# A change to a kernel

A Trainium2 kernel in raw Bass. Each change is traced through the code before it is run; then its result is given, and at the end why.

## The reference

~~~python
import numpy as np
import jax
import jax.numpy as jnp
def _softmax(x, axis=-1):
    return jax.nn.softmax(x, axis=axis)
def _gelu(x):
    return jax.nn.gelu(x, approximate=True)
def _silu(x):
    return jax.nn.silu(x)
def _sigmoid(x):
    return jax.nn.sigmoid(x)
def _layernorm(x, axis=-1, eps=1e-05):
    m = jnp.mean(x, axis=axis, keepdims=True)
    v = jnp.var(x, axis=axis, keepdims=True)
    return (x - m) / jnp.sqrt(v + eps)
def _scatter_add(tgt, idx, src, axis=0):
    return tgt.at[idx].add(src)
def _segment_sum(src, seg, n):
    return jax.ops.segment_sum(src, seg, n)
kernel_name = 'mk_adj_resnorm_d1_adj_r2_fc2b85'
def setup_inputs(seed: int=0):
    np.random.seed(seed)
    _w = jnp.asarray
    def _rec_inputs():
        import jax
        import jax.numpy as jnp
        _gk = jax.random.key(seed)
        x = -0.000929 + 1 * jax.random.normal(jax.random.fold_in(_gk, 1), (8192, 128), jnp.float32)
        _a = jax.random.bernoulli(jax.random.fold_in(_gk, 2), 0.000488281, (8192, 8192))
        _a = jnp.logical_or(_a, jnp.eye(8192, dtype=bool))
        _af = _a.astype(jnp.float32)
        _af = _af * jax.random.uniform(jax.random.fold_in(_gk, 3), (8192, 8192), jnp.float32, 0.05, 1)
        adj = _af
        return (x, adj)
    x, adj = _rec_inputs()
    def _L0_gnn_setup():
        import jax, jax.numpy as jnp
        import numpy as np
        N, D = (4096, 128)
        key = jax.random.key(seed)
        k1, k2 = jax.random.split(key)
        h = jax.random.normal(k1, (N, D), dtype=jnp.float32)
        adj = jax.random.uniform(k2, (N, N), dtype=jnp.float32)
        I = jnp.eye(N, dtype=jnp.float32)
        lambda_ = jnp.array(1.0, dtype=jnp.float32)
        return {'h': h, 'adj': adj, 'I': I, 'lambda_': lambda_}
    _L0_gnn_all = _L0_gnn_setup()
    _L0_gnn_in = {k: v for k, v in _L0_gnn_all.items() if k in ('lambda_',)}
    del _L0_gnn_all
    return {'x': x, 'adj': adj, 'L0_gnn_lambda_': _L0_gnn_in['lambda_']}
def reference(x, adj, L0_gnn_lambda_):
    import jax
    import jax.numpy as jnp
    def _L0_gnn_ref(h, adj, I, lambda_):
        import jax, jax.numpy as jnp
        import numpy as np
        N, D = (4096, 128)
        lambda_max = 1.0 + jax.nn.relu(lambda_)
        alpha = (2.0 * lambda_max - 2.0) / lambda_max
        beta = 2.0 / lambda_max
        Ak = alpha * I + beta * adj
        row_sum = Ak.sum(axis=1)
        d_inv_sqrt = jnp.power(row_sum, -0.5)
        d_inv_sqrt = jnp.where(jnp.isinf(d_inv_sqrt), 0.0, d_inv_sqrt)
        A = d_inv_sqrt[:, None] * Ak * d_inv_sqrt[None, :]
        return A @ h
    eye = jnp.eye(8192, dtype=adj.dtype)
    x = _layernorm(x + _L0_gnn_ref(x, adj, eye, L0_gnn_lambda_), axis=-1)
    return x
_drawn_inputs = setup_inputs
def setup_inputs(seed=0):
    import zlib
    import numpy as np
    out = dict(_drawn_inputs(seed))
    spreads = {}
    factors = {}
    for name, (base, spread) in spreads.items():
        noise = np.random.default_rng([zlib.crc32(name.encode()), seed]).standard_normal(out[name].shape)
        drawn = base * np.exp(spread * noise) if base else spread * noise
        out[name] = jnp.asarray(drawn.astype(out[name].dtype))
    for name, factor in factors.items():
        out[name] = (out[name] * factor).astype(out[name].dtype)
    return out
~~~

## The kernel

This version passes the check below.

~~~python
from contextlib import ExitStack
import concourse.bass as bass
from concourse import mybir
ALU = mybir.AluOpType
ACT = mybir.ActivationFunctionType
AXIS = mybir.AxisListType
F32 = mybir.dt.float32
F32R = mybir.dt.float32r
P = 128
K = 4
W = P * K
D = 128
HALF = 2 * W
EPS = 1e-5
SLOTS = 17
BAND = 4
HELD_MAX = 12
LEAD = 4
BANKS = 3
LAG = 2
HI_BUFS = 4
SPLIT_FROM = 3
EPI_SLOTS = 5
Y_BUFS = 4
RESIDENT = 4
TURN_LAG = 2
STATS_LAG = 4
NORM_LAG = 9
LOAD_US = 2.49
FLAT_FROM = 11
WIDE_FROM = 11
WIDE_SLOTS = 2
def due_step(r, c, np_):
    if c == np_ - 5:
        return np_ - 4 + r % 2
    if c == np_ - 4 and r < 4:
        return np_ - 2
    return c if c < np_ - 4 else np_ - 1
class Block:
    def __init__(self, r, c, flat=False):
        self.r, self.c, self.flat = r, c, flat
        self.sum_no = self.flat_no = self.piece = None
        self.opens = False
        self.m = None
        self.halves = []
        self.slot = self.round = None
        self.after_sum = self.after_flat = self.after_product = None
class Item:
    def __init__(self, r, blocks):
        self.r, self.blocks = r, blocks
        self.g = self.bank = self.resident = None
class Step:
    def __init__(self, t, np_, kept, places):
        self.t = t
        row = t + 1
        self.ups = [Block(row, c, (row, c) not in places) for c in range(np_ - 1, t, -1)] if row < np_ else []
        self.flats = [b for b in self.ups if b.flat]
        for j, b in enumerate(self.flats):
            b.piece = j
        self.sums = [b for b in self.ups if not b.flat]
        if self.sums:
            self.sums[0].opens = True
        self.ups = self.flats + self.sums
        held, below, again = [], [], []
        for r in range(row if t >= 0 else 0):
            due = [c for c in range(r, t + 1) if (c if (r, c) in kept else due_step(r, c, np_)) == t]
            if due:
                item = Item(r, [kept.get((r, c)) or Block(r, c) for c in due])
                (held if due == [t] and (r, t) in kept else again).append(item)
        if t >= 0:
            below = [Item(r, [Block(r, t)]) for r in range(row, np_)]
        if row == np_:
            again.sort(key=lambda x: (x.r < np_ - RESIDENT - 2, x.r))
        self.held, self.below, self.again = held, below, again
        self.items = held + below + again
        self.order = self.arrange()
    def arrange(self):
        ups = [("sum", b) for b in self.ups]
        held = [("mul", x) for x in self.held]
        rest = [("mul", x) for x in self.below + self.again]
        order = []
        if self.below and ups:
            order += [ups.pop(0), rest.pop(0)]
        lead = min(LEAD - 1, len(ups))
        while lead or held:
            if lead:
                order.append(ups.pop(0))
                lead -= 1
            if held:
                order.append(held.pop(0))
        while ups:
            if rest:
                order.append(rest.pop(0))
            order.append(ups.pop(0))
        order += rest
        if not self.ups:
            return order
        row = self.t + 1
        at = max(i for i, e in enumerate(order) if e[0] == "sum") + 1
        if self.below:
            at = max(at, 4)
        out, todo = order[:at] + [("fold", row)], ["rows", "scale", "ready"]
        for e in order[at:]:
            out.append(e)
            if e[0] == "mul" and todo:
                out.append((todo.pop(0), row))
        return out + [(k, row) for k in todo]
class Plan:
    def __init__(self, np_):
        self.np_ = np_
        kept = {}
        places = self.choose(np_)
        self.steps = []
        for t in range(-1, np_):
            st = Step(t, np_, kept, places)
            self.steps.append(st)
            for b in st.sums:
                kept[(b.r, b.c)] = b
        self.number()
        self.place()
    def choose(self, np_):
        held = set()
        load = [0] * (np_ + 1)
        for d in range(np_):
            for r in range(min(np_ - d, FLAT_FROM)):
                span = range(r, r + d + 1)
                if d < BAND or all(load[s] < HELD_MAX for s in span):
                    held.add((r, r + d))
                    for s in span:
                        load[s] += 1
        return held
    def split_quota(self, st):
        if st.t < SPLIT_FROM:
            return 0
        gathers = sum(x.r < self.np_ - RESIDENT for x in st.items)
        products = sum(len(x.blocks) for x in st.items)
        loads = len(st.ups) + sum(b.sum_no is None for x in st.items for b in x.blocks)
        vector = 0.6 * gathers + 2.44 * len(st.sums) + (6.2 if st.ups else 2.4 * self.np_)
        tensor = 3.41 * products + (1 if st.ups else 0.64 * self.np_)
        even = int((0.97 * tensor - vector) / 1.43)
        if st.t < self.np_ // 2:
            even = min(even, int((tensor - LOAD_US * loads + 4) / 0.31))
        return max(0, min(2 * products, even))
    def number(self):
        self.products, self.sums, self.flats, self.halves, self.loads = [], [], [], [], []
        self.split_end, self.plain_end = {}, {}
        self.at, self.release = {}, {}
        self.last_lower = {}
        self.gathers, self.half_step = [], []
        pos = 0
        for st in self.steps:
            quota = self.split_quota(st)
            oldest = st.t if st.ups else st.t - 1
            forced = [b for x in st.items for b in x.blocks if b.c < oldest]
            free = sum(len(x.blocks) for x in st.items) - len(forced)
            quota, done = max(0, min(quota - 2 * len(forced), 2 * free)), 0
            for kind, e in st.order:
                pos += 1
                if kind == "sum":
                    if e.flat:
                        e.flat_no = len(self.flats)
                        self.flats.append(e)
                    else:
                        e.sum_no = len(self.sums)
                        self.sums.append(e)
                    self.loads.append(e)
                    self.at[e] = self.release[e] = pos
                elif kind == "mul":
                    if e.r >= self.np_ - RESIDENT:
                        e.resident = e.r - (self.np_ - RESIDENT)
                    else:
                        e.g = len(self.gathers)
                        self.gathers.append(e)
                        e.bank = e.g % BANKS
                    for b in e.blocks:
                        b.m = len(self.products)
                        self.products.append(b)
                        if b.c < oldest:
                            split = 2
                        else:
                            done += 1
                            split = done * quota // free - (done - 1) * quota // free
                        for h in range(2 - split, 2):
                            b.halves.append((h, len(self.halves)))
                            self.halves.append(2 * b.m + h + 1)
                            self.half_step.append(st.t)
                        if split:
                            self.split_end[b.c] = 2 * b.m + 2
                        if split < 2:
                            self.plain_end[b.c] = 2 * b.m + 2
                        if b not in self.at:
                            self.loads.append(b)
                            self.at[b] = pos
                        self.release[b] = pos
                        if b.c == b.r - 1:
                            self.last_lower[b.r] = e
        self.wide_half = next(n for n, v in enumerate(self.half_step) if v >= WIDE_FROM)
        last = {}
        self.hi_user = []
        for n in range(len(self.halves)):
            self.hi_user.append(last.get(self.hi_buf(n)))
            last[self.hi_buf(n)] = n
        final = self.steps[-1]
        rotating = [x for x in final.items if x.g is not None]
        self.first_final = rotating[0].g
        for i, x in enumerate(rotating):
            x.bank = i % (BANKS - 1)
    def hi_buf(self, n):
        return n % HI_BUFS if n < self.wide_half else (n - self.wide_half) % (HI_BUFS + 2 * WIDE_SLOTS)
    def bank_free(self, x):
        if x.g >= self.first_final:
            return max(self.first_final, x.g - (BANKS - 2))
        return x.g - (BANKS - 1)
    def place(self):
        last = [None] * SLOTS
        rounds = [0] * SLOTS
        free = set(range(SLOTS))
        self.epi = self.wide = None
        wide = {b for st in self.steps if st.t >= WIDE_FROM for x in st.items for b in x.blocks}
        late = {b for st in self.steps[-2:] for x in st.items for b in x.blocks}
        def freed(s):
            return self.release[last[s]] if last[s] else 0
        for b in self.loads:
            if self.epi is None and b in late and b.sum_no is None:
                self.epi = sorted(free, key=freed)[:EPI_SLOTS]
                self.epi_before = [last[s] for s in self.epi]
                free -= set(self.epi)
            if self.wide is None and b in wide:
                self.wide = sorted(free, key=freed)[:WIDE_SLOTS]
                self.wide_before = [last[s] for s in self.wide]
                free -= set(self.wide)
            s = min(free, key=freed)
            assert freed(s) < self.at[b]
            if last[s]:
                if last[s].m is not None:
                    b.after_product = 2 * last[s].m + 2
                elif last[s].flat:
                    b.after_flat = last[s].flat_no + 1
                else:
                    b.after_sum = last[s].sum_no + 1
            rounds[s] += 1
            b.slot, b.round = s, rounds[s]
            last[s] = b
def flat_parts(j, n):
    run, parts = n * W, []
    lo, end = j * K * W, (j + 1) * K * W
    while lo < end:
        k = lo // run
        hi = min((k + 1) * run, end)
        parts.append((k, lo // (K * W) - k * run // (K * W), lo - j * K * W, hi - j * K * W))
        lo = hi
    return parts
def gnn_resnorm(nc, x, adj, flat, lam, out):
    N = x.shape[0]
    NP = N // W
    LAST = NP - 1
    plan = Plan(NP)
    flat_of = {st.t + 1: len(st.flats) for st in plan.steps}
    flat_from = {r: sum(flat_of[q] for q in range(r)) for r in flat_of}
    PARTS = max((p[1] + 1 for r, n in flat_of.items() for j in range(n) for p in flat_parts(j, n)), default=1)
    held_sums = {st.t + 1: len(st.sums) for st in plan.steps}
    sums_to = {st.t + 1: sum(len(v.sums) for v in plan.steps if v.t <= st.t) for st in plan.steps}
    final = plan.steps[-1]
    final_items = [e for _, e in final.order]
    final_blocks = [(e, b) for e, x in enumerate(final_items) for b in x.blocks]
    ends = {e: q for q, (e, _) in enumerate(final_blocks)}
    first_resident = NP - RESIDENT
    adj_rows = adj.rearrange("c r p f -> (c r p) f")
    x_rows = x.rearrange("(r p k) d -> (r p) (k d)", p=P, k=K)
    out_rows = out.rearrange("(r p k) d -> (r p) (k d)", p=P, k=K)
    with ExitStack() as ctx:
        def sb(name, shape, dtype=F32):
            return ctx.enter_context(nc.sbuf_tensor(name, shape, dtype))
        def ps(name, shape):
            return ctx.enter_context(nc.psum_tensor(name, shape, F32))
        def sem(name):
            return ctx.enter_context(nc.semaphore(name))
        acc = sb("acc", [P, first_resident * W])
        part = sb("part", [P, HALF])
        xin = sb("xin", [P, W])
        y = sb("y", [P, 2, W])
        y_hi = sb("y_hi", [P, Y_BUFS, W], F32R)
        y_lo = sb("y_lo", [P, Y_BUFS, W], F32R)
        hi = sb("hi", [P, HI_BUFS, HALF], F32R)
        neg_half = sb("neg_half", [P, K])
        neg_one = sb("neg_one", [P, K])
        eps = sb("eps", [P, K])
        ident = sb("ident", [P, P])
        lam_sb = sb("lam_sb", [P, 1])
        coef = sb("coef", [P, 8])
        alpha, beta = coef[:, 4:5], coef[:, 3:4]
        rs = sb("rs", [P, 5, K])
        flat_sum = sb("flat_sum", [P, NP, K, PARTS])
        flat_all = sb("flat_all", [P, K])
        row_all = sb("row_all", [P, K])
        base = sb("base", [P, K])
        d_all = sb("d_all", [P, NP * K])
        own = sb("own", [P, NP * K])
        nbr = sb("nbr", [P, NP * K])
        stats = sb("stats", [P, 2, K, 6])
        mv = sb("mv", [P, NP, K, 2])
        rstd = sb("rstd", [P, NP, K])
        shift = sb("shift", [P, NP, K])
        var_eps = sb("var_eps", [P, K])
        nmean = sb("nmean", [P, K])
        with ExitStack() as early:
            slots = [early.enter_context(nc.sbuf_tensor(f"slot{s}", [P, K * W], F32)) for s in range(SLOTS)]
        slots_r = [sb(f"slot_r{s}", [P, K * W], F32R) for s in range(SLOTS)]
        prod = ps("prod", [P, BANKS * 512])
        row_ps = ps("row_ps", [P, 512])
        resident = ps("resident", [P, RESIDENT * 512])
        slot_loaded = [sem(f"slot_loaded{s}") for s in range(SLOTS)]
        x_loaded = sem("x_loaded")
        xe_loaded = [sem(f"xe_loaded{e}") for e in range(NP)]
        lam_loaded = sem("lam_loaded")
        pool_set = sem("pool_set")
        ident_set = sem("ident_set")
        dve_chain = sem("dve_chain")
        pool_chain = sem("pool_chain")
        summed = sem("summed")
        flat_summed = sem("flat_summed")
        folded = sem("folded")
        row_summed = sem("row_summed")
        pow_asked = sem("pow_asked")
        pow_done = sem("pow_done")
        x_centred = sem("x_centred")
        y_ready = sem("y_ready")
        y_parts = sem("y_parts")
        hi_ready = sem("hi_ready")
        lo_ready = sem("lo_ready")
        multiplied = sem("multiplied")
        gathered = sem("gathered")
        scales_ready = sem("scales_ready")
        staged = sem("staged")
        own_scaled = sem("own_scaled")
        transposed = sem("transposed")
        mixed = sem("mixed")
        stats_done = sem("stats_done")
        norm_ready = sem("norm_ready")
        normed = sem("normed")
        stored = sem("stored")
        def adj_block(b):
            if b.flat:
                return flat[flat_from[b.r] + b.piece]
            return adj_rows[(b.c * NP + b.r) * P:(b.c * NP + b.r + 1) * P, :]
        def bank(x):
            if x.resident is not None:
                return resident[:, x.resident * 512:(x.resident + 1) * 512]
            return prod[:, x.bank * 512:(x.bank + 1) * 512]
        def hi_part(n, dtype=F32R):
            j = plan.hi_buf(n)
            if j < HI_BUFS:
                return hi[:, j, :] if dtype == F32R else hi[:, j, :].bitcast(F32)
            s, cols = plan.wide[(j - HI_BUFS) // 2], slice(j % 2 * HALF, (j % 2 + 1) * HALF)
            return slots_r[s][:, cols] if dtype == F32R else slots_r[s][:, cols].bitcast(F32)
        def panel(r):
            if r < first_resident:
                return acc[:, r * W:(r + 1) * W]
            j = r - first_resident
            return slots[plan.epi[K]][:, j * W:(j + 1) * W]
        def turned(e):
            return row_ps[:, :] if e % 2 else prod[:, (BANKS - 1) * 512:BANKS * 512]
        def wait_load(eng, b):
            eng.wait_ge(slot_loaded[b.slot], 16 * b.round)
        def slot_free(eng, b):
            if b.m is not None:
                eng.wait_ge(multiplied, 2 * b.m + 2)
            elif b.flat:
                eng.wait_ge(flat_summed, b.flat_no + 1)
            else:
                eng.wait_ge(summed, b.sum_no + 1)
        def own_x(e):
            return slots[plan.epi[e // K]][:, e % K * W:(e % K + 1) * W]
        def by_k(ap):
            return ap.rearrange("p (k d) -> p k d", k=K)
        block = ctx.enter_context(nc.Block())
        @block.sync
        def _(sp):
            def load_x(r):
                if r >= 1:
                    sp.wait_ge(y_ready, r)
                sp.dma_start(xin[:, :], x_rows[r * P:(r + 1) * P, :]).then_inc(x_loaded, 16)
            def load(b):
                if b.after_sum is not None:
                    sp.wait_ge(summed, b.after_sum)
                if b.after_flat is not None:
                    sp.wait_ge(flat_summed, b.after_flat)
                if b.after_product is not None:
                    sp.wait_ge(multiplied, b.after_product)
                sp.dma_start(slots[b.slot][:, :], adj_block(b)).then_inc(slot_loaded[b.slot], 16)
            def load_own(e, x):
                slot_free(sp, plan.epi_before[e // K])
                sp.dma_start(own_x(e), x_rows[x.r * P:(x.r + 1) * P, :]).then_inc(xe_loaded[e], 16)
            sp.dma_start(lam_sb[:, :], lam[0:1, 0:1].to_broadcast([P, 1])).then_inc(lam_loaded, 16)
            load_x(0)
            for st in plan.steps:
                for n, (kind, e) in enumerate(st.order):
                    if kind == "sum":
                        load(e)
                    elif kind == "mul":
                        for b in e.blocks:
                            if b.sum_no is None:
                                load(b)
                    if n == 8 and 0 <= st.t < LAST:
                        load_x(st.t + 1)
                if st.t == LAST - 1:
                    for e, x in enumerate(final_items):
                        load_own(e, x)
            for e, x in enumerate(final_items):
                sp.wait_ge(normed, e + 1)
                sp.dma_start(out_rows[x.r * P:(x.r + 1) * P, :], own_x(e)).then_inc(stored, 16)
            sp.wait_ge(stored, NP * 16)
        @block.tensor
        def _(pe):
            def product(x, b):
                p, q = b.c % 2, b.c % Y_BUFS
                first, last = b is x.blocks[0], b is x.blocks[-1]
                begins = first and (x.resident is None or b.c == 0)
                if len(b.halves) < 2:
                    pe.wait_ge(y_ready, b.c + 1)
                if first and x.resident is None and plan.bank_free(x) > 0:
                    pe.wait_ge(gathered, plan.bank_free(x))
                wait_load(pe, b)
                split = [h for h, _ in b.halves]
                plain = [k for k in range(K) if k // 2 not in split]
                done = 0
                for k in plain:
                    done += 1
                    mm = pe.matmul(bank(x), y[:, p, k * D:(k + 1) * D], slots[b.slot][:, k * W:(k + 1) * W],
                                   start=(begins and done == 1), stop=(last and done == K),
                                   skip_group_check=x.resident is not None)
                    if k % 2:
                        mm.then_inc(multiplied, 1)
                for h, n in b.halves:
                    pe.wait_ge(y_parts, b.c - SPLIT_FROM + 1)
                    pe.wait_ge(lo_ready, n + 1)
                    for j in range(2):
                        done += 1
                        k = 2 * h + j
                        cols = slice(k * D, (k + 1) * D)
                        hi_k = hi_part(n)[:, j * W:(j + 1) * W]
                        pe.matmul(bank(x), y_hi[:, q, cols], hi_k, start=(begins and done == 1), stop=False,
                                  skip_group_check=x.resident is not None)
                        pe.matmul(bank(x), y_hi[:, q, cols], slots_r[b.slot][:, k * W:(k + 1) * W],
                                  start=False, stop=False, skip_group_check=x.resident is not None)
                        mm = pe.matmul(bank(x), y_lo[:, q, cols], hi_k, start=False, stop=(last and done == K),
                                       skip_group_check=x.resident is not None)
                    mm.then_inc(multiplied, 1)
            def row_sums(r):
                pe.wait_ge(folded, r + 1)
                if r == 0:
                    pe.wait_ge(ident_set, 1)
                n = P if held_sums[r] else 1
                for k in range(K):
                    mm = pe.transpose(row_ps[:, k * P:k * P + n], part[:n, k:W:K], ident[:n, :n])
                mm.then_inc(row_summed, 1)
            def turn(e):
                x = final_items[e]
                if x.resident is None:
                    pe.wait_ge(gathered, x.g + 1)
                else:
                    pe.wait_ge(staged, sum(v.resident is not None for v in final_items[:e + 1]))
                if e == 0:
                    pe.wait_ge(gathered, plan.first_final)
                if e >= 2:
                    pe.wait_ge(mixed, e - 1)
                for k in range(K):
                    mm = pe.transpose(turned(e)[:, k * P:(k + 1) * P], panel(x.r)[:, k::K], ident[:, :])
                mm.then_inc(transposed, 1)
            for st in plan.steps[:-1]:
                for kind, e in st.order:
                    if kind == "mul":
                        for b in e.blocks:
                            product(e, b)
                    elif kind == "rows":
                        row_sums(e)
            for q, (e, b) in enumerate(final_blocks):
                product(final_items[e], b)
                for f, end in ends.items():
                    if end + TURN_LAG == q:
                        turn(f)
            for f, end in ends.items():
                if end + TURN_LAG >= len(final_blocks):
                    turn(f)
        @block.vector
        def _(dve):
            link_count = [0]
            gather_count = [0]
            def link(ins):
                link_count[0] += 1
                ins.then_inc(dve_chain, 1)
                dve.wait_ge(dve_chain, link_count[0])
            dve.wait_ge(lam_loaded, 16)
            link(nc.vector.tensor_scalar(coef[:, 0:1], lam_sb[:, :], 0.0, 1.0, ALU.max, ALU.add))
            link(nc.vector.reciprocal(coef[:, 1:2], coef[:, 0:1]))
            link(nc.vector.tensor_scalar(coef[:, 2:3], coef[:, 0:1], 2.0, -2.0, ALU.mult, ALU.add))
            link(nc.vector.tensor_scalar(beta, coef[:, 1:2], 2.0, None, ALU.mult))
            link(nc.vector.tensor_tensor(alpha, coef[:, 2:3], coef[:, 1:2], ALU.mult))
            def block_sum(b):
                src = slots[b.slot][:, :]
                wait_load(dve, b)
                if b.opens:
                    if b.r >= 1:
                        dve.wait_ge(row_summed, b.r)
                    nc.vector.tensor_tensor(part[:, :], src[:, :HALF], src[:, HALF:], ALU.add).then_inc(summed, 1)
                else:
                    dve.wait_ge(summed, b.sum_no)
                    link(nc.vector.tensor_tensor(part[:, :], part[:, :], src[:, :HALF], ALU.add))
                    nc.vector.tensor_tensor(part[:, :], part[:, :], src[:, HALF:], ALU.add).then_inc(summed, 1)
            def split_lo(b):
                for h, n in b.halves:
                    cols = slice(h * HALF, (h + 1) * HALF)
                    dve.wait_ge(hi_ready, n + 1)
                    nc.vector.tensor_tensor(slots_r[b.slot][:, cols], slots[b.slot][:, cols],
                                            hi_part(n, F32), ALU.subtract).then_inc(lo_ready, 1)
            def gather(x):
                if x.resident is None:
                    dve.wait_ge(multiplied, 2 * x.blocks[-1].m + 2)
                    nc.vector.tensor_tensor(panel(x.r), panel(x.r), bank(x), ALU.add).then_inc(gathered, 1)
            def gather_to(count):
                while gather_count[0] < count:
                    gather(plan.gathers[gather_count[0]])
                    gather_count[0] += 1
            def low_row(r):
                x = plan.last_lower[r]
                if x.resident is None:
                    gather_to(x.g + 1)
                    dve.wait_ge(gathered, x.g + 1)
                    lower = panel(r)
                else:
                    dve.wait_ge(multiplied, 2 * x.blocks[-1].m + 2)
                    lower = bank(x)
                if held_sums[r]:
                    dve.wait_ge(summed, sums_to[r])
                    return nc.vector.tensor_tensor(part[0:1, :W], part[0:1, :W], lower[0:1, :], ALU.add)
                dve.wait_ge(row_summed, r)
                return nc.vector.tensor_copy(part[0:1, :W], lower[0:1, :])
            def fold(r):
                if flat_of[r]:
                    dve.wait_ge(flat_summed, flat_from[r] + flat_of[r])
                    link(nc.vector.tensor_reduce(flat_all[:, :], flat_sum[:, r, :, :], AXIS.X, ALU.add))
                    nc.vector.tensor_scalar(base[:, :], flat_all[:, :], beta, alpha, ALU.mult, ALU.add)
                if held_sums[r]:
                    dve.wait_ge(summed, sums_to[r])
                    ins = nc.vector.tensor_tensor(part[:, :W], part[:, :W], part[:, W:], ALU.add)
                    if r >= 1:
                        link(ins)
                        ins = low_row(r)
                else:
                    ins = low_row(r)
                ins.then_inc(folded, 1)
            def scale(r):
                dve.wait_ge(row_summed, r + 1)
                if held_sums[r]:
                    link(nc.vector.tensor_reduce(row_all[:, :], by_k(row_ps[:, :]), AXIS.X, ALU.add))
                    row = row_all[:, :]
                else:
                    row = row_ps[:, 0:W:P]
                if flat_of[r]:
                    link(nc.vector.scalar_tensor_tensor(rs[:, 0, :], row, beta, base[:, :], ALU.mult, ALU.add))
                else:
                    link(nc.vector.tensor_scalar(rs[:, 0, :], row, beta, alpha, ALU.mult, ALU.add))
                link(nc.vector.tensor_scalar(rs[:, 1, :], rs[:, 0, :], 0.0, None, ALU.is_equal))
                nc.vector.tensor_tensor(rs[:, 2, :], rs[:, 0, :], rs[:, 1, :], ALU.add).then_inc(pow_asked, 1)
                link(nc.vector.tensor_scalar(rs[:, 3, :], rs[:, 1, :], -1.0, 1.0, ALU.mult, ALU.add))
            def ready(r):
                dve.wait_ge(pow_done, r + 1)
                d = d_all[:, r * K:(r + 1) * K]
                link(nc.vector.tensor_tensor(d, rs[:, 4, :], rs[:, 3, :], ALU.mult))
                dve.wait_ge(x_centred, r + 1)
                if r >= 2:
                    dve.wait_ge(multiplied, max(plan.plain_end.get(r - 2, 0), plan.split_end.get(r - Y_BUFS, 0)))
                nc.vector.tensor_tensor(by_k(y[:, r % 2, :])[:, :, 1:], by_k(xin[:, :])[:, :, 1:],
                                        d.unsqueeze(2).to_broadcast([P, K, D - 1]), ALU.mult).then_inc(y_ready, 1)
                if r >= SPLIT_FROM:
                    dve.wait_ge(y_ready, r + 1)
                    link(nc.vector.tensor_copy(y_hi[:, r % Y_BUFS, :], y[:, r % 2, :]))
                    nc.vector.tensor_tensor(y_lo[:, r % Y_BUFS, :], y[:, r % 2, :],
                                            y_hi[:, r % Y_BUFS, :].bitcast(F32), ALU.subtract).then_inc(y_parts, 1)
            def panel_stats(e):
                b, r = e % 2, final_items[e].r
                z = own_x(e)
                dve.wait_ge(transposed, e + 1)
                dve.wait_ge(own_scaled, e + 1)
                for k in range(K):
                    cols = slice(k * D + 1, (k + 1) * D)
                    ins = nc.vector.scalar_tensor_tensor(z[:, cols], turned(e)[:, cols],
                                                         nbr[:, r * K + k:r * K + k + 1], z[:, cols],
                                                         ALU.mult, ALU.add)
                ins.then_inc(mixed, 1)
                dve.wait_ge(mixed, e + 1)
                for k in range(K):
                    ins = nc.vector.bn_stats(stats[:, b, k, :], z[:, k * D:(k + 1) * D])
                link(ins)
                for k in range(K):
                    ins = nc.vector.bn_aggr(mv[:, e, k, :], stats[:, b, k, :])
                ins.then_inc(stats_done, 1)
            dve.wait_ge(pool_set, 1)
            for st in plan.steps[:-1]:
                for kind, e in st.order:
                    if kind == "sum":
                        if not e.flat:
                            block_sum(e)
                    elif kind == "mul":
                        for b in e.blocks:
                            split_lo(b)
                        if e.g is not None:
                            gather_to(e.g - LAG + 1)
                    elif kind == "fold":
                        fold(e)
                    elif kind == "scale":
                        scale(e)
                    elif kind == "ready":
                        ready(e)
            dve.wait_ge(y_ready, NP)
            nc.vector.tensor_scalar(nbr[:, :], d_all[:, :], beta, None, ALU.mult)
            link(nc.vector.tensor_tensor(own[:, :], d_all[:, :], d_all[:, :], ALU.mult))
            link(nc.vector.tensor_scalar(own[:, :], own[:, :], alpha, 1.0, ALU.mult, ALU.add))
            nc.vector.sem_inc(scales_ready, 1)
            gather_to(plan.first_final)
            for q, (e, b) in enumerate(final_blocks):
                split_lo(b)
                for f, end in ends.items():
                    if end + LAG == q and final_items[f].g is not None:
                        gather_to(final_items[f].g + 1)
                    if end + STATS_LAG == q:
                        panel_stats(f)
            for f, end in ends.items():
                if end + LAG >= len(final_blocks) and final_items[f].g is not None:
                    gather_to(final_items[f].g + 1)
                if end + STATS_LAG >= len(final_blocks):
                    panel_stats(f)
        @block.gpsimd
        def _(pool):
            link_count = [0]
            def link(ins):
                link_count[0] += 1
                ins.then_inc(pool_chain, 1)
                pool.wait_ge(pool_chain, link_count[0])
            nc.gpsimd.memset(neg_half[:, :], -0.5)
            nc.gpsimd.memset(neg_one[:, :], -1.0)
            nc.gpsimd.memset(eps[:, :], EPS)
            nc.gpsimd.memset(y[:, :, :], 1.0)
            nc.gpsimd.memset(flat_sum[:, :, :, :], 0.0)
            link(nc.gpsimd.memset(ident[:, :], 0.0))
            nc.gpsimd.affine_select(out=ident[:, :], in_=ident[:, :], compare_op=ALU.not_equal, fill=1.0,
                                    base=0, pattern=[[-1, P]], channel_multiplier=1).then_inc(ident_set, 1)
            nc.gpsimd.memset(acc[:, :], 0.0).then_inc(pool_set, 1)
            pool.wait_ge(pool_set, 1)
            def centre(r):
                pool.wait_ge(x_loaded, 16 * (r + 1))
                v = by_k(xin[:, :])
                nc.gpsimd.tensor_tensor(v[:, :, 1:], v[:, :, 1:], v[:, :, 0:1].to_broadcast([P, K, D - 1]),
                                        ALU.subtract).then_inc(x_centred, 1)
            def power(r):
                pool.wait_ge(pow_asked, r + 1)
                nc.gpsimd.tensor_tensor(rs[:, 4, :], rs[:, 2, :], neg_half[:, :], ALU.pow).then_inc(pow_done, 1)
            def scale_own(e):
                r = final_items[e].r
                pool.wait_ge(xe_loaded[e], 16)
                z = by_k(own_x(e))
                nc.gpsimd.tensor_tensor(z, z, own[:, r * K:(r + 1) * K].unsqueeze(2).to_broadcast([P, K, D]),
                                        ALU.mult).then_inc(own_scaled, 1)
            def norm_scales(e):
                pool.wait_ge(stats_done, e + 1)
                link(nc.gpsimd.tensor_tensor(var_eps[:, :], mv[:, e, :, 1], eps[:, :], ALU.add))
                nc.gpsimd.tensor_tensor(nmean[:, :], mv[:, e, :, 0], neg_one[:, :], ALU.mult)
                link(nc.gpsimd.tensor_tensor(rstd[:, e, :], var_eps[:, :], neg_half[:, :], ALU.pow))
                nc.gpsimd.tensor_tensor(shift[:, e, :], nmean[:, :], rstd[:, e, :],
                                        ALU.mult).then_inc(norm_ready, 1)
            centre(0)
            for r in range(NP):
                power(r)
                if r + 1 < NP:
                    centre(r + 1)
            pool.wait_ge(scales_ready, 1)
            for e in range(NP):
                scale_own(e)
            for e in range(NP):
                norm_scales(e)
        @block.scalar
        def _(act):
            def split_hi(b):
                for h, n in b.halves:
                    wait_load(act, b)
                    if plan.hi_user[n] is not None:
                        act.wait_ge(multiplied, plan.halves[plan.hi_user[n]])
                    elif plan.hi_buf(n) >= HI_BUFS:
                        slot_free(act, plan.wide_before[(plan.hi_buf(n) - HI_BUFS) // 2])
                    nc.scalar.activation(hi_part(n), slots[b.slot][:, h * HALF:(h + 1) * HALF],
                                         ACT.Copy).then_inc(hi_ready, 1)
            def flat_sums(b):
                wait_load(act, b)
                for k, j, lo, hi_ in flat_parts(b.piece, flat_of[b.r]):
                    part_of = slots[b.slot][:, lo:hi_]
                    ins = nc.scalar.activation(part_of, part_of, ACT.Copy, accum_out=flat_sum[:, b.r, k, j:j + 1])
                ins.then_inc(flat_summed, 1)
            def stage(x):
                if x.resident == 0:
                    slot_free(act, plan.epi_before[K])
                act.wait_ge(multiplied, 2 * x.blocks[-1].m + 2)
                nc.scalar.activation(panel(x.r), bank(x), ACT.Copy).then_inc(staged, 1)
            def normalise(e):
                z = own_x(e)
                act.wait_ge(norm_ready, e + 1)
                for k in range(K):
                    ins = nc.scalar.activation(z[:, k * D:(k + 1) * D], z[:, k * D:(k + 1) * D], ACT.Identity,
                                               bias=shift[:, e, k:k + 1], scale=rstd[:, e, k:k + 1])
                ins.then_inc(normed, 1)
            act.wait_ge(pool_set, 1)
            for st in plan.steps[:-1]:
                for kind, e in st.order:
                    if kind == "sum":
                        if e.flat:
                            flat_sums(e)
                    elif kind == "mul":
                        for b in e.blocks:
                            split_hi(b)
            for q, (e, b) in enumerate(final_blocks):
                split_hi(b)
                for f, end in ends.items():
                    if end + 1 == q and final_items[f].resident is not None:
                        stage(final_items[f])
                    if end + NORM_LAG == q:
                        normalise(f)
            for f, end in ends.items():
                if end + 1 >= len(final_blocks) and final_items[f].resident is not None:
                    stage(final_items[f])
                if end + NORM_LAG >= len(final_blocks):
                    normalise(f)
def kernel(x, adj, L0_gnn_lambda_):
    import numpy as np
    import concourse.bacc as bacc
    from concourse.bass_utils import run_bass_kernel_spmd
    x, adj, lam = np.asarray(x), np.asarray(adj), np.asarray(L0_gnn_lambda_)
    NP = x.shape[0] // W
    blocks = adj.reshape(NP, W, NP, P, K).transpose(2, 0, 3, 4, 1).reshape(NP, NP, P, K * W)
    flats = []
    for st in Plan(NP).steps:
        if st.flats:
            rows = adj[(st.t + 1) * W:(st.t + 2) * W].reshape(P, K, NP, W)[:, :, [b.c for b in st.flats], :]
            flats.append(rows.reshape(P, len(st.flats), K * W).transpose(1, 0, 2))
    arrays = {"x_dram": np.ascontiguousarray(x), "adj_dram": np.ascontiguousarray(blocks),
              "flat_dram": np.ascontiguousarray(np.concatenate(flats)),
              "lam_dram": np.ascontiguousarray(lam.reshape(1, 1))}
    nc = bacc.Bacc("TRN2", target_bir_lowering=False, num_devices=1)
    args = [nc.dram_tensor(n, a.shape, mybir.dt.from_np(a.dtype), kind="ExternalInput").ap()
            for n, a in arrays.items()]
    out = nc.dram_tensor("out_dram", x.shape, F32, kind="ExternalOutput").ap()
    gnn_resnorm(nc, *args, out)
    r = run_bass_kernel_spmd(nc, [arrays], core_ids=[0])
    return r.results[0]["out_dram"]
~~~

## The check

Each version is built for the chip and then run in the instruction-level simulator with its race detector on. The run must end, and the outputs must be finite and agree with the reference within bounds. A version can fail by a data race, a semaphore race, a deadlock, NaN or inf, wrong values, a read of memory that it has not written, or a refusal by the build. The simulator fills memory that was never written with NaN and refuses most reads of bytes that still belong to an earlier tile.

## Change 1, to the kernel above

~~~diff
--- before.py
+++ after.py
@@ -16,16 +16,16 @@
 BAND = 4
 HELD_MAX = 12
 LEAD = 4
-BANKS = 3
-LAG = 2
+BANKS = 4
+LAG = 3
 HI_BUFS = 4
 SPLIT_FROM = 3
 EPI_SLOTS = 5
 Y_BUFS = 4
-RESIDENT = 4
-TURN_LAG = 2
-STATS_LAG = 4
-NORM_LAG = 9
+RESIDENT = 3
+TURN_LAG = 3
+STATS_LAG = 5
+NORM_LAG = 10
 LOAD_US = 2.49
 FLAT_FROM = 11
 WIDE_FROM = 11
~~~

### Trace

1. The hunk, line by line.
- `BANKS` 3→4: `prod` grows to 4 PSUM banks; it also alters `e.bank`, `bank_free`, the final banks and the even bank of `turned`.
- `LAG` 2→3: Vector gathers later.
- `RESIDENT` 4→3: `resident` has 3 banks and `first_resident` is 13, so `acc` has 13 panels. Row 12 becomes a gathered row, and the final order and split quotas shift.
- `TURN_LAG`, `STATS_LAG`, `NORM_LAG` +1 each: places in the final loops of PE, Vector and ScalarE.

2. PSUM space: `prod` 4 + `row_ps` 1 + `resident` 3 = 8 banks. The Trainium skill's PSUM page gives 8 banks per partition, so it fits exactly, as 3+1+4 did.

3. SBUF space. Is there room for 2048 more bytes per partition?
- Large: acc 26624, part 4096, xin 2048, y 4096, y_hi and y_lo 16384, hi 16384, slots 17×8192 = 139264 (`slots_r` is taken after `early` closes, over the same bytes). Sum 208896.
- Small: eight [P,4] tensors 128, ident 512, lam 4, coef 32, rs 80, d_all/own/nbr 768, stats 192, mv 512, rstd/shift 512. Sum 2740.
- `flat_sum` needs PARTS. `choose`: the d<4 band loads the middle to 10; at d=4, (0,4), (1,5), (5,9), (6,10), (10,14) enter. Row 0 keeps columns 0..4, so n=11; run k=1 covers pieces 2.75 to 5.5, which is 4 parts. PARTS=4, 1024 bytes.
- Total 212660. With each tensor rounded to 32 bytes, 212832. The Trainium skill's SBUF page gives about 208 KiB usable, 212992. It fits by at most about 160 bytes; anything the builder reserves besides is not printed. A thin margin, not an overflow.

4. Ordinary bank rotation. Item g uses bank g%4, and PE waits `gathered >= g-3`, which is the gather of item g-4. Item 4: wait for 1, bank 0 gathered. At item g Vector runs `gather_to(e.g - LAG + 1)` = g-2 gathers. PE at g needs g-3, issued at Vector's item g-1, before `split_lo` of g. No cycle, and no bank is overwritten early.

5. Row 12 is now gathered. Who clears its panel? `memset(acc[:, :], 0.0)` covers all 13 panels, and Vector waits `pool_set`. In `fold(12)`, `low_row` takes the gather branch: `gather_to(x.g + 1)`, then waits `gathered`. `last_lower[12]` is `below[0]` of step 11, placed second in the order; the fold is at index 4 or later. PE reaches that product on gathers already issued. Closed.

6. Residents 13..15: `begins` is true only at c=0, one clear per bank, and each bank has one row, so no clear hits another group. `stage` writes `slots[plan.epi[4]]` at j=0..2, inside 4 quarters. The final sort key is `r < 11`: order 11,12,13,14,15,0..10. Row 13 comes before 14 and 15, so its `slot_free` guards the others, and the `staged` count matches that order.

7. Final banks: i%3 in 0..2, while even turns use bank 3. Bank 3 held ordinary items; `turn(0)` waits `gathered >= first_final`, so those reads are over. Final items wait `max(first_final, g-2)`: the previous user i-3 has been gathered at count g-2. Row 1 is i=3, bank 0, and waits for row 11's gather. Correct.

8. Final deadlock? Item i starts at q at least end(i-3)+3. Vector gathers i-3 at end+3, after `split_lo` of that q. `split_lo` needs ScalarE; its 8 half buffers come back from products about four earlier, so PE need not have passed q. PE then gets its gather.

9. Turns: PE's turn(f) at end+3 waits for the gather Vector issued at that same q, and for `mixed >= f-1`. panel_stats(f-2) stands at end(f-2)+5, which is at most end(f)+3. It waits for turn(f-2), already issued at end(f-2)+3. In Vector's loop older stats precede the newer gather, and need only older turns. In the tail each f is gathered before its stats. ScalarE's normalise at end+10 needs stats from end+5. No cycle.

10. `ready(r)` waits for `plain_end[r-2]` and `split_end[r-4]`, whose products lie in earlier steps. The last item g there needs g-3 gathers; Vector has issued g-2. `rows` lies behind items already provided for. Quotas only move blocks between full fp32 and the split path, with forced blocks still split, so values stay close.

11. Slots: after epi (5) and wide (2), 10 rotate; an item takes at most 4 blocks, so `assert freed(s) < self.at[b]` should hold under the new final order. Load waits name earlier items only.

12. No fault found. Riskiest access: the even turn into bank 3, closed by `pe.wait_ge(gathered, plan.first_final)`. The remaining doubt is the thin SBUF margin, which would be a build refusal. Forecast: it passes.

Verdict before the run: it passes the check (chance of passing: 80 in 100).

### Result

The version failed with a data race.

~~~text
RaceCondition: Single-core race (core 0)
READ(acc) without proper synchronization with prior op WRITE(acc) which is DVE instruction #569, but this READ is only synchronized with DVE instructions through #565.
Prior Instruction I-5516 : DVE TensorTensor wait:S[multiplied]>=360 out=[dt.float32@acc_set+5120:[[6656, 128], [1, 512]]] in=[dt.float32@acc_set+5120:[[6656, 128], [1, 512]], dt.float32@prod_set+1024:[[2048, 128], [1, 512]]] op=AluOpType.add  update:S[gathered]++1
Current Instruction I-5528 : DVE TensorTensor wait:S[multiplied]>=372 out=[dt.float32@acc_set+5120:[[6656, 128], [1, 512]]] in=[dt.float32@acc_set+5120:[[6656, 128], [1, 512]], dt.float32@prod_set:[[2048, 128], [1, 512]]] op=AluOpType.add  update:S[gathered]++1
~~~

## Trying a fix

The message names two Vector gathers of one panel: element 5120 of `acc` is row 10, and counts 360 and 372 are products 179 (step 11) and 185 (step 12). Only row 9 is gathered between them, so their numbers are g-2 and g. PE waits `gathered >= g-3`, which covers items up to g-4. With `LAG = 2` the earlier gather was issued before `scale(13)`, whose links ordered it before the later one. `LAG = 3` moves it to row 0's item, behind `ready(13)`, with no covering wait left. Queue order alone does not complete a read-after-write. A repair must make every gather wait for the previous gather of its own row; placed inside `gather`, the wait serves ordinary, fold and final calls alike and keeps the new lag.

~~~diff
--- before.py
+++ after.py
@@ -517,4 +517,7 @@
                 if x.resident is None:
                     dve.wait_ge(multiplied, 2 * x.blocks[-1].m + 2)
+                    before = max((v.g + 1 for v in plan.gathers[:x.g] if v.r == x.r), default=0)
+                    if before:
+                        dve.wait_ge(gathered, before)
                     nc.vector.tensor_tensor(panel(x.r), panel(x.r), bank(x), ALU.add).then_inc(gathered, 1)
             def gather_to(count):
~~~

Gathers are issued in number order, so count `v.g + 1` covers the last write of the panel, and Vector has already issued everything that the wait needs; no cycle arises. No memory is added. The first gather of a row stays guarded by `pool_set`. The remaining risk is another Vector dependency that leaned on the old lags, or a fault in the final turns that this race hid; their waits appear explicit, so a pass is likely. Chance of passing: 85 in 100.

The patched version passed the check.

The run confirms that a wait on the row's earlier gather clears the race, and that the new counts, SBUF total and final turns satisfy the check; it was not run on a chip. For the check it cures the fault. "A repair must make every gather wait" overstates: from four gathers apart, PE's `gathered` wait behind `multiplied` already orders them.

## Why change 1 failed

The deciding rule is the message's own, and the Trainium skill's VectorE page agrees: program order does not make a same-engine read-after-write safe. Before the change, the `link` waits of `scale` and `ready` happened to fall between the two adds. That page also measured that one intervening Vector instruction removes the staleness; here row 9's gather intervenes.

On a chip. Only the checker objects to this; by the code and the pages no harm to the result on a chip follows (not run).

The trace in hindsight. Step 4 went wrong by omission. It asked only whether a PSUM bank is reused early: "No cycle, and no bank is overwritten early." The other operand of the gather, `panel(x.r)`, is read and written by every gathered item of that row, and no step asked what orders one add to it after the last.

The printed code showed it. `held` puts row 10 fourth among step 11's gathered items and second among step 12's, closer together than PE's bank wait reaches. Listing Vector's instructions around `fold`, `scale` and `ready` for `LAG` 2 and 3 shows the linked instructions leaving the gap.

Step 5 covered only row 12's clearing and `low_row`. Step 12's riskiest access, the even turn, was not where the run failed. The failing run stopped before it could test the final loops; the patched version keeps them and passed.

To carry over. When a change delays a read-modify-write such as `gather` on one engine, find the closest two uses of the same accumulator and name the wait between them at the new lag, since waits of unrelated instructions may have supplied the order before.
